# A change to a kernel

A Trainium2 kernel in Tile for eight cores. Each change is traced through the code before it is run; then its result is given, and at the end why.

## The inputs

From the reference program:

~~~python
kernel_name = 'mk_recurrent_d1_jaxref_r4_8e75fa'
~~~

The reference program's inputs, by name, type and shape, before any split over the cores:

~~~text
L0_attn_x: bfloat16 [8, 1024, 256]
L0_attn_Wq: bfloat16 [256, 256]
L0_attn_Wk: bfloat16 [256, 256]
L0_attn_Wv: bfloat16 [256, 256]
L0_attn_Wo: bfloat16 [256, 256]
L0_attn_rel_emb: bfloat16 [32, 16]
L0_ffn_router_weight: bfloat16 [8, 256]
L0_ffn_gate_up_proj: bfloat16 [8, 512, 256]
L0_ffn_down_proj: bfloat16 [8, 256, 256]
~~~

## The kernel

This version passes the check below. Lines that stand in the diff are not repeated here, as marked.

~~~python
import numpy as np
import ml_dtypes
from math import log
import concourse.bass as bass
# ... lines 5 to 16 stand in the diff
    return {
        "L0_attn_x": (MESH, None, None),
        "L0_ffn_gate_up_proj": (MESH, None, None),
        "L0_ffn_down_proj": (MESH, None, None),
    }
def _rope_table():
    inv = 1.0 / 10000.0 ** (np.arange(0, HD, 2, dtype=np.float32) / HD)
    fr = np.outer(np.arange(S, dtype=np.float32), inv)
    emb = np.concatenate([fr, fr], -1)
    blk = np.concatenate([np.cos(emb).T, np.sin(emb).T], 0)
    return np.tile(blk, (4, 1)).astype(np.float32)
def _buckets():
    rp = np.arange(256)
    large = 16 + (np.log(np.maximum(rp.astype(np.float32), 1.0) / np.float32(16)) / np.float32(log(8)) * np.float32(16)).astype(np.int32)
    return np.where(rp < 16, rp, np.minimum(large, 31))
def _bias_onehot():
    b = _buckets()
    o = np.zeros((33, 384), np.float32)
    for j in range(383):
        d = j - 127
        if d < 0:
            o[32, j] = 1.0
        else:
            o[b[d], j] += 1.0
            o[31, j] -= 1.0
    return o
# ... lines 43 to 85 stand in the diff
        VA = kp.tile([128, NT, H, 17], BF, name="VA")
        EB = kp.tile([128, H, 256], BF, name="EB")
        wall = kp.tile([128, 8, 1536], BF, name="wall")
# ... lines 89 to 274 stand in the diff
~~~

## The check

Each version is built for the chip and then run in the instruction-level simulator with its race detector on. The run must end, and the outputs must be finite and agree with the reference within bounds. A version can fail by a data race, a semaphore race, a deadlock, NaN or inf, wrong values, a read of memory that it has not written, or a refusal by the build. The simulator fills memory that was never written with NaN and refuses most reads of bytes that still belong to an earlier tile. Tile gives a tile its slot at its first write; tiles of one tag take their slots in the order in which the code first writes them, while other ready work may be reordered; a deadlock over slots is found when the kernel is built.

## Change 1, to the kernel above

~~~diff
--- before.py
+++ after.py
@@ -5,12 +5,16 @@
 from concourse import mybir
 F32 = mybir.dt.float32
 BF = mybir.dt.bfloat16
+I32 = mybir.dt.int32
+U32 = mybir.dt.uint32
 ACT = mybir.ActivationFunctionType
 ALU = mybir.AluOpType
 AX = mybir.AxisListType
 BFN = ml_dtypes.bfloat16
 S, D, H, HD, E, F = 1024, 256, 16, 16, 8, 256
 NT = S // 128
+NSL = 23
+RW = 258
 MESH = ("core_a", "core_b", "hbm")
 GROUP = [list(range(8))]
 def input_shard_spec():
@@ -43,43 +47,79 @@
 def _dupsum():
     r = np.arange(128)
     return ((r[:, None] // 32 == r[None] // 32) & (r[:, None] % 16 == r[None] % 16)).astype(np.float32)
+def _bf_consts():
+    i = np.eye(128, dtype=np.float32)
+    u = np.triu(np.ones((128, 128), np.float32), 1)
+    return np.concatenate([i, i[::-1], _dupsum(), u, np.ones((128, 128), np.float32)], 1).astype(BFN)
+def _row_ids():
+    t = np.arange(NT)[None, :, None] * 128 + np.arange(128)[:, None, None]
+    return (t + 1024 * np.arange(2)[None, None, :]).astype(np.int32)
+def _small_consts():
+    e = np.arange(8, dtype=np.float32)
+    t = np.arange(24, dtype=np.float32)
+    return np.tile(np.concatenate([e, t])[None], (128, 1)).astype(np.float32)
 def kernel(tc, ins, outs):
     nc = tc.nc
     x = ins["L0_attn_x"]
     out = outs[0]
-    c_id = nc.inline_tensor(np.eye(128, dtype=np.float32).astype(BFN), name="c_ident")
-    c_flip = nc.inline_tensor(np.eye(128, dtype=np.float32)[::-1].astype(BFN), name="c_flip")
+    c_bf = nc.inline_tensor(_bf_consts(), name="c_bf")
     c_rope = nc.inline_tensor(_rope_table(), name="c_rope")
     c_oh = nc.inline_tensor(_bias_onehot().astype(BFN), name="c_bias_onehot")
-    c_dup = nc.inline_tensor(_dupsum().astype(BFN), name="c_dupsum")
+    c_rid = nc.inline_tensor(_row_ids().reshape(128, 16), name="c_rid")
+    c_sm = nc.inline_tensor(_small_consts(), name="c_small")
     eb_dram = nc.dram_tensor("eb_scratch", [16, 384], BF)
-    with tc.sbuf_pool(name="const", bufs=1) as cp, tc.sbuf_pool(name="keep", bufs=1) as kp:
+    xg_d = nc.dram_tensor("xg_scratch", [NSL * 128, RW], BF)
+    y_d = nc.dram_tensor("y_scratch", [2 * S, D], BF)
+    with (
+        tc.sbuf_pool(name="const", bufs=1) as cp,
+        tc.sbuf_pool(name="keep", bufs=1) as kp,
+        tc.sbuf_pool(name="tmp", bufs=2) as tp,
+        tc.psum_pool(name="psS", bufs=2) as pS,
+        tc.psum_pool(name="psA", bufs=1) as pA,
+        tc.psum_pool(name="psM", bufs=3) as pM,
+    ):
+        def misc(dt=F32):
+            t = pM.tile([128, 512], F32, tag="m")
+            return t if dt == F32 else t[:].bitcast(BF)
         xb = kp.tile([128, NT, D], BF, name="xb")
-        nc.sync.dma_start(out=xb[:], in_=x[0].rearrange("(t p) d -> p t d", p=128))
-        ident = cp.tile([128, 128], BF, name="ident")
-        nc.scalar.dma_start(out=ident[:], in_=c_id[:, :])
-        flip = cp.tile([128, 128], BF, name="flip")
-        nc.scalar.dma_start(out=flip[:], in_=c_flip[:, :])
+        xr = x[0].rearrange("(t p) d -> p t d", p=128)
+        nc.sync.dma_start(out=xb[:, 0:4, :], in_=xr[:, 0:4, :])
+        nc.scalar.dma_start(out=xb[:, 4:8, :], in_=xr[:, 4:8, :])
+        cbf = cp.tile([128, 640], BF, name="cbf")
+        nc.sync.dma_start(out=cbf[:], in_=c_bf[:, :])
+        ident, flip, dup, utri, ones = (cbf[:, i * 128:(i + 1) * 128] for i in range(5))
         wraw = {}
         for nm in ("Wq", "Wk", "Wv", "Wo"):
-            w = cp.tile([128, 2, D], BF, name="w_" + nm)
-            (nc.scalar if nm in ("Wq", "Wv") else nc.sync).dma_start(out=w[:], in_=ins["L0_attn_" + nm][:, :].rearrange("(b p) n -> p b n", p=128))
-            wraw[nm] = w
+            wraw[nm] = cp.tile([128, 2, D], BF, name="w_" + nm)
+        def loadw(eng, nm):
+            eng.dma_start(out=wraw[nm][:], in_=ins["L0_attn_" + nm][:, :].rearrange("(b p) n -> p b n", p=128))
+        gu = cp.tile([128, 4, D], BF, name="gu")
+        nc.sync.dma_start(out=gu[:], in_=ins["L0_ffn_gate_up_proj"][0].rearrange("(b p) d -> p b d", p=128))
+        dn = cp.tile([128, 2, F], BF, name="dn")
+        nc.scalar.dma_start(out=dn[:], in_=ins["L0_ffn_down_proj"][0].rearrange("(b p) d -> p b d", p=128))
+        rw = cp.tile([E, D], BF, name="rw")
+        nc.scalar.dma_start(out=rw[:], in_=ins["L0_ffn_router_weight"][:, :])
+        loadw(nc.sync, "Wq")
+        loadw(nc.scalar, "Wk")
         rope = cp.tile([128, S], F32, name="rope")
         nc.sync.dma_start(out=rope[:], in_=c_rope[:, :])
-        dup = cp.tile([128, 128], BF, name="dup")
-        nc.scalar.dma_start(out=dup[:], in_=c_dup[:, :])
         oh = cp.tile([33, 384], BF, name="oh")
         nc.scalar.dma_start(out=oh[:], in_=c_oh[:, :])
         rel = cp.tile([33, H], BF, name="rel")
         nc.vector.memset(rel[:], -30000.0)
         nc.scalar.dma_start(out=rel[0:32, :], in_=ins["L0_attn_rel_emb"][:, :])
-        rw = cp.tile([E, D], BF, name="rw")
-        nc.scalar.dma_start(out=rw[:], in_=ins["L0_ffn_router_weight"][:, :])
-        gu = cp.tile([128, 4, D], BF, name="gu")
-        nc.sync.dma_start(out=gu[:], in_=ins["L0_ffn_gate_up_proj"][0].rearrange("(b p) d -> p b d", p=128))
-        dn = cp.tile([128, 2, F], BF, name="dn")
-        nc.sync.dma_start(out=dn[:], in_=ins["L0_ffn_down_proj"][0].rearrange("(b p) d -> p b d", p=128))
+        loadw(nc.sync, "Wv")
+        sm = cp.tile([128, 32], F32, name="sm")
+        nc.sync.dma_start(out=sm[:], in_=c_sm[:, :])
+        xn = kp.tile([128, NT, 2, RW], BF, name="xn")
+        rid = cp.tile([128, 16], I32, name="rid")
+        nc.sync.dma_start(out=rid[:], in_=c_rid[:, :])
+        loadw(nc.sync, "Wo")
+        fill = kp.tile([128, RW], BF, name="fill")
+        nc.gpsimd.memset(fill[:], 2.0)
+        nc.scalar.dma_start(out=xg_d[:, :].rearrange("(s p) d -> p s d", p=128), in_=fill[:].unsqueeze(1).to_broadcast([128, NSL, RW]))
+        for t in range(NT):
+            nc.gpsimd.tensor_copy(xn[:, t, :, 256:258].bitcast(I32), rid[:, 2 * t:2 * t + 2].unsqueeze(2))
         xnT = kp.tile([128, 2, S], BF, name="xnT")
         QT = [kp.tile([128, S], BF, name="QT%d" % g) for g in range(4)]
         KT = [kp.tile([128, S], BF, name="KT%d" % g) for g in range(4)]
@@ -89,186 +129,258 @@
         G = kp.tile([128, NT, D], F32, name="G")
         ctx = kp.tile([128, NT, D], BF, name="ctx")
         ymine = kp.tile([128, NT, D], BF, name="ymine")
-        with tc.psum_pool(name="ps1", bufs=2) as pp, tc.sbuf_pool(name="tmp1", bufs=2) as tp:
-            wmine = kp.tile([128, 1536], BF, name="wmine")
-            for db in range(2):
-                pt = pp.tile([128, 512], BF, tag="ptw")
-                for fb in range(4):
-                    nc.tensor.transpose(pt[:, fb * 128:(fb + 1) * 128], gu[:, fb, db * 128:(db + 1) * 128], ident[:])
-                nc.vector.tensor_copy(wmine[:, db * 512:(db + 1) * 512], pt[:])
-            pt = pp.tile([128, 512], BF, tag="ptw")
-            for fb in range(2):
-                for hb in range(2):
-                    nc.tensor.transpose(pt[:, fb * 256 + hb * 128: fb * 256 + hb * 128 + 128], dn[:, hb, fb * 128:(fb + 1) * 128], ident[:])
-            nc.vector.tensor_copy(wmine[:, 1024:1536], pt[:])
-            with tc.collective(replica_groups=GROUP, shared_outs=[wall[:]], sems=1) as cc:
-                (recv,) = cc.sems
-                cc.remote_dma_broadcast_einops(wall[:], wmine[:], remote_sem=recv, repeat="R p f -> S p R f")
-                cc.wait_inc(recv, 16, acquire=[wall[:]])
-            pb = pp.tile([128, 512], F32, tag="pa")
-            nc.tensor.matmul(pb[0:16, 0:384], lhsT=rel[:], rhs=oh[:], start=True, stop=True)
-            eb0 = tp.tile([16, 384], BF, name="eb0")
-            nc.scalar.activation(eb0[:], pb[0:16, 0:384], ACT.Exp)
-            nc.sync.dma_start(out=eb_dram[:, :], in_=eb0[:])
-            ebr = tp.tile([128, H, 256], BF, name="ebr", bufs=1)
-            nc.sync.dma_start(out=ebr[:], in_=bass.AP(eb_dram, 0, [[1, 128], [384, 16], [1, 256]]))
-            for h in range(0, H, 2):
-                pe = pp.tile([128, 512], F32, tag="pa")
-                nc.tensor.matmul(pe[:], lhsT=flip[:], rhs=ebr[:, h:h + 2, :].rearrange("p h c -> p (h c)"), start=True, stop=True)
-                nc.vector.tensor_copy(EB[:, h:h + 2, :].rearrange("p h c -> p (h c)"), pe[:])
-            st = tp.tile([128, NT, 6], F32, name="st")
-            mv = tp.tile([128, NT, 2], F32, name="mv")
-            for t in range(NT):
+        st = tp.tile([128, NT, 6], F32, name="st", bufs=1)
+        mv = tp.tile([128, NT, 2], F32, name="mv", bufs=1)
+        ve = tp.tile([128, NT], F32, name="ve", bufs=1)
+        mh = tp.tile([128, NT], F32, name="mh", bufs=1)
+        rstd = tp.tile([128, NT], F32, name="rstd", bufs=1)
+        nc.gpsimd.memset(mh[:], -0.5)
+        for hf in range(2):
+            ts = slice(4 * hf, 4 * hf + 4)
+            for t in range(4 * hf, 4 * hf + 4):
                 nc.vector.bn_stats(st[:, t, :], xb[:, t, :])
                 nc.vector.bn_aggr(mv[:, t, :], st[:, t, :])
-            ve = tp.tile([128, NT], F32, name="ve")
-            nc.vector.tensor_scalar(ve[:], mv[:, :, 1], 1e-5, None, ALU.add)
-            mh = tp.tile([128, NT], F32, name="mh")
-            nc.gpsimd.memset(mh[:], -0.5)
-            rstd = tp.tile([128, NT], F32, name="rstd")
-            nc.gpsimd.tensor_tensor(rstd[:], ve[:], mh[:], ALU.pow)
-            xn = tp.tile([128, NT, D], BF, name="xn")
+            nc.vector.tensor_scalar(ve[:, ts], mv[:, ts, 1], 1e-5, None, ALU.add)
+            nc.gpsimd.tensor_tensor(rstd[:, ts], ve[:, ts], mh[:, ts], ALU.pow)
+            for t in range(4 * hf, 4 * hf + 4):
+                nc.vector.tensor_scalar(xn[:, t, 0, 0:256], xb[:, t, :], mv[:, t, 0:1], rstd[:, t:t + 1], ALU.subtract, ALU.mult)
+                nc.gpsimd.tensor_copy(xn[:, t, 1, 0:256], xn[:, t, 0, 0:256])
+            for db in range(2):
+                px = misc(BF)
+                for i in range(4):
+                    nc.tensor.transpose(px[:, i * 128:(i + 1) * 128], xn[:, 4 * hf + i, 0, db * 128:(db + 1) * 128], ident)
+                nc.vector.tensor_copy(xnT[:, db, hf * 512:hf * 512 + 512], px[:, 0:512])
+        prt = misc(BF)
+        rwT = tp.tile([128, 2, E], BF, name="rwT", bufs=1)
+        for b in range(2):
+            nc.tensor.transpose(prt[:, b * 8:b * 8 + 8], rw[:, b * 128:(b + 1) * 128], ident[0:8, 0:8])
+        nc.vector.tensor_copy(rwT[:], prt[:, 0:16].rearrange("p (b e) -> p b e", b=2))
+        plg = misc()
+        for t in range(NT):
+            for b in range(2):
+                nc.tensor.matmul(plg[:, t * 8:t * 8 + 8], lhsT=xnT[:, b, t * 128:(t + 1) * 128], rhs=rwT[:, b, :], start=b == 0, stop=b == 1)
+        r1 = lambda shape, dt, nm: tp.tile(shape, dt, name=nm, bufs=1)
+        lg = r1([128, NT, E], F32, "lg")
+        nc.vector.tensor_copy(lg[:], plg[:, 0:64].rearrange("p (t e) -> p t e", t=NT))
+        srt = r1([128, NT, 8], F32, "srt")
+        ix = r1([128, NT, 8], U32, "ix")
+        for t in range(NT):
+            nc.vector.max(srt[:, t, :], lg[:, t, :])
+            nc.vector.max_index(ix[:, t, :], srt[:, t, :], lg[:, t, :])
+        ixf = r1([128, NT, 2], F32, "ixf")
+        nc.vector.tensor_copy(ixf[:], ix[:, :, 0:2])
+        pick = r1([128, NT, 2, E], BF, "pick")
+        nc.vector.tensor_tensor(pick[:].rearrange("p t k e -> p (t k) e"), ixf[:].rearrange("p t k -> p (t k)").unsqueeze(2).to_broadcast([128, 16, 8]),
+                                sm[:, 0:8].unsqueeze(1).to_broadcast([128, 16, 8]), ALU.is_equal)
+        both = r1([128, NT, E], BF, "both")
+        nc.vector.tensor_tensor(both[:], pick[:, :, 0, :], pick[:, :, 1, :], ALU.add)
+        prk = misc()
+        rk = prk[:, 0:72].rearrange("p (t e) -> p t e", e=8)
+        nc.tensor.matmul(rk[:, 0:8, :], lhsT=utri, rhs=both[:], start=True, stop=False, skip_group_check=True)
+        for t in range(NT):
+            nc.tensor.matmul(rk[:, t + 1:9, :], lhsT=ones, rhs=both[:, t, :].unsqueeze(1).to_broadcast([128, 8 - t, E]), start=False, stop=t == NT - 1, skip_group_check=True)
+        ni = r1([128, E], I32, "ni")
+        nc.vector.tensor_scalar(ni[:], rk[:, 8, :], 127.0, None, ALU.add)
+        ns = r1([128, E], I32, "ns")
+        nc.vector.tensor_scalar(ns[:], ni[:], 7, None, ALU.logical_shift_right)
+        nf = r1([128, E], F32, "nf")
+        nc.vector.tensor_copy(nf[:], ns[:])
+        one8 = r1([128, E], F32, "one8")
+        nc.gpsimd.memset(one8[:], 1.0)
+        end = r1([128, E], F32, "end")
+        nc.vector.tensor_tensor_scan(end[:], one8[:], nf[:], 0.0, ALU.mult, ALU.add)
+        beg = r1([128, E], F32, "beg")
+        nc.vector.tensor_tensor(beg[:], end[:], nf[:], ALU.subtract)
+        nc.vector.tensor_scalar(beg[:], beg[:], 128.0, None, ALU.mult)
+        slot = r1([128, NT, E], F32, "slot")
+        nc.vector.tensor_tensor(slot[:], rk[:, 0:8, :], beg[:].unsqueeze(1).to_broadcast([128, NT, E]), ALU.add)
+        sel = r1([128, NT, 2, E], F32, "sel")
+        nc.vector.tensor_tensor(sel[:], pick[:], slot[:].unsqueeze(2).to_broadcast([128, NT, 2, E]), ALU.mult)
+        sid = r1([128, NT, 2], F32, "sid")
+        nc.vector.tensor_reduce(sid[:], sel[:], AX.X, ALU.add)
+        sidx = r1([128, 16], U32, "sidx")
+        nc.vector.tensor_copy(sidx[:], sid[:].rearrange("p t k -> p (t k)"))
+        scat = []
+        for t in range(NT):
+            for k in range(2):
+                i = nc.gpsimd.indirect_dma_start(
+                    out=xg_d[:, :], out_offset=bass.IndirectOffsetOnAxis(ap=sidx[:, 2 * t + k:2 * t + k + 1], axis=0),
+                    in_=xn[:, t, k, :], in_offset=None)
+                for p in scat:
+                    tc.declare_no_dep(i.ins, p.ins, reason="slots are distinct")
+                scat.append(i)
+        cmpt = r1([128, 24, E], F32, "cmpt")
+        nc.vector.tensor_tensor(cmpt[:], end[:].unsqueeze(1).to_broadcast([128, 24, E]), sm[:, 8:32].unsqueeze(2).to_broadcast([128, 24, E]), ALU.is_le)
+        etf = r1([128, 24], F32, "etf")
+        nc.vector.tensor_reduce(etf[:], cmpt[:], AX.X, ALU.add)
+        eti = r1([128, 24], I32, "eti")
+        nc.vector.tensor_scalar(eti[:], etf[:], 7.0, None, ALU.min)
+        dd = r1([128, NT], F32, "dd")
+        nc.vector.tensor_tensor(dd[:], srt[:, :, 1], srt[:, :, 0], ALU.subtract)
+        ee = r1([128, NT], F32, "ee")
+        nc.scalar.activation(ee[:], dd[:], ACT.Exp)
+        wden = r1([128, NT], F32, "wden")
+        nc.vector.tensor_scalar(wden[:], ee[:], 2.0, 2.0, ALU.mult, ALU.add)
+        w1 = kp.tile([128, NT], F32, name="w1")
+        nc.vector.reciprocal(w1[:], wden[:])
+        w2 = kp.tile([128, NT], F32, name="w2")
+        nc.vector.tensor_tensor(w2[:], w1[:], ee[:], ALU.mult)
+        wmine = kp.tile([128, 1536], BF, name="wmine")
+        for db in range(2):
+            pt = misc(BF)
+            for fb in range(4):
+                nc.tensor.transpose(pt[:, fb * 128:(fb + 1) * 128], gu[:, fb, db * 128:(db + 1) * 128], ident)
+            nc.scalar.copy(wmine[:, db * 512:(db + 1) * 512], pt[:, 0:512])
+        pt = misc(BF)
+        for fb in range(2):
+            for hb in range(2):
+                nc.tensor.transpose(pt[:, fb * 256 + hb * 128: fb * 256 + hb * 128 + 128], dn[:, hb, fb * 128:(fb + 1) * 128], ident)
+        nc.scalar.copy(wmine[:, 1024:1536], pt[:, 0:512])
+        with tc.collective(replica_groups=GROUP, shared_outs=[wall[:]], sems=1) as cc:
+            (recv,) = cc.sems
+            cc.remote_dma_broadcast_einops(wall[:], wmine[:], remote_sem=recv, repeat="R p f -> S p R f")
+            cc.wait_inc(recv, 16, acquire=[wall[:]])
+        pb = misc()
+        nc.tensor.matmul(pb[0:16, 0:384], lhsT=rel[:], rhs=oh[:], start=True, stop=True)
+        eb0 = tp.tile([16, 384], BF, name="eb0", bufs=1)
+        nc.scalar.activation(eb0[:], pb[0:16, 0:384], ACT.Exp)
+        nc.sync.dma_start(out=eb_dram[:, :], in_=eb0[:])
+        ebr = tp.tile([128, H, 256], BF, name="ebr", bufs=1)
+        nc.sync.dma_start(out=ebr[:], in_=bass.AP(eb_dram, 0, [[1, 128], [384, 16], [1, 256]]))
+        def padded(nm):
+            wp = cp.tile([128, 2, H, 4, 8], BF, name="p_" + nm)
+            wv = wraw[nm][:].rearrange("p b (h u e) -> p b h u e", h=H, u=2)
+            for b in range(2):
+                nc.gpsimd.tensor_copy(wp[:, b, :, 0:2, :], wv[:, b])
+                nc.gpsimd.tensor_scalar(wp[:, b, :, 2, :], wv[:, b, :, 1, :], -1.0, 0.0, ALU.mult, ALU.add)
+                nc.gpsimd.tensor_copy(wp[:, b, :, 3, :], wv[:, b, :, 0, :])
+            return wp[:].rearrange("p b h u e -> p b (h u e)")
+        wqp, wkp = padded("Wq"), padded("Wk")
+        nc.gpsimd.memset(VA[:, :, :, 16:17], 1.0)
+        def qk(g, n):
+            sl = slice(n * 512, n * 512 + 512)
+            pq = misc()
+            for b in range(2):
+                nc.tensor.matmul(pq[:], lhsT=wqp[:, b, g * 128:(g + 1) * 128], rhs=xnT[:, b, sl], start=b == 0, stop=b == 1)
+            nc.vector.scalar_tensor_tensor(QT[g][:, sl], pq[:], 0.25, rope[:, sl], ALU.mult, ALU.mult)
+            pk = misc()
+            for b in range(2):
+                nc.tensor.matmul(pk[:], lhsT=wkp[:, b, g * 128:(g + 1) * 128], rhs=xnT[:, b, sl], start=b == 0, stop=b == 1)
+            ka = tp.tile([128, 512], BF, name="ka")
+            nc.vector.tensor_tensor(ka[:], pk[:], rope[:, sl], ALU.mult)
+            pd = misc()
+            nc.tensor.matmul(pd[:], lhsT=dup, rhs=ka[:], start=True, stop=True)
+            nc.scalar.copy(KT[g][:, sl], pd[:])
+        def vproj(t):
+            pv = misc()
+            for b in range(2):
+                nc.tensor.matmul(pv[:, 0:256], lhsT=xnT[:, b, t * 128:(t + 1) * 128], rhs=wraw["Wv"][:, b, :], start=b == 0, stop=b == 1)
+            nc.scalar.copy(VA[:, t, :, 0:16], pv[:, 0:256].rearrange("p (h e) -> p h e", h=H))
+        for n in range(2):
+            for t in range(4 * n, 4 * n + 4):
+                vproj(t)
+            for g in range(4):
+                qk(g, n)
+        for h in range(0, H, 2):
+            pe = misc()
+            nc.tensor.matmul(pe[:], lhsT=flip, rhs=ebr[:, h:h + 2, :].rearrange("p h c -> p (h c)"), start=True, stop=True)
+            nc.vector.tensor_copy(EB[:, h:h + 2, :].rearrange("p h c -> p (h c)"), pe[:])
+        yscat = []
+        with tc.high_priority(offset=0):
+            for pr in range(12):
+                nn = min(2, NSL - 2 * pr)
+                xgs = tp.tile([128, 2, RW], BF, tag="xgs", bufs=3)
+                nc.sync.dma_start(out=xgs[:, 0:nn, :], in_=xg_d[256 * pr:256 * pr + 128 * nn, :].rearrange("(s p) d -> p s d", p=128))
+                pt = misc(BF)
+                for i in range(nn):
+                    for db in range(2):
+                        nc.tensor.transpose(pt[:, (2 * i + db) * 128:(2 * i + db) * 128 + 128], xgs[:, i, db * 128:(db + 1) * 128], ident)
+                xgT = tp.tile([128, 4, 128], BF, tag="xgT", bufs=2)
+                nc.vector.tensor_copy(xgT[:, 0:2 * nn, :], pt[:, 0:256 * nn].rearrange("p (i q) -> p i q", q=128))
+                py = misc()
+                ysb = tp.tile([128, 2, D], BF, tag="ysb", bufs=3)
+                for i in range(nn):
+                    ti = 2 * pr + i
+                    wst = tp.tile([128, 1536], BF, tag="wst", bufs=3)
+                    er = nc.sync.value_load(eti[0:1, ti:ti + 1], min_val=0, max_val=7)
+                    nc.sync.dma_start(out=wst[:], in_=wall[:, bass.ds(er, 1), :].rearrange("p o f -> p (o f)"))
+                    pg = misc()
+                    for fb in range(4):
+                        for b in range(2):
+                            nc.tensor.matmul(pg[:, fb * 128:(fb + 1) * 128], lhsT=wst[:, b * 512 + fb * 128: b * 512 + fb * 128 + 128], rhs=xgT[:, 2 * i + b, :], start=b == 0, stop=b == 1)
+                    th = tp.tile([128, 256], BF, tag="th", bufs=2)
+                    nc.scalar.activation(th[:], pg[:, 0:256], ACT.Tanh, scale=0.5)
+                    ga = tp.tile([128, 256], F32, tag="ga", bufs=2)
+                    nc.vector.scalar_tensor_tensor(ga[:], th[:], 1.0, pg[:, 0:256], ALU.add, ALU.mult)
+                    hT = tp.tile([128, 2, 128], BF, tag="hT", bufs=2)
+                    nc.vector.tensor_tensor(hT[:].rearrange("p b q -> p (b q)"), ga[:], pg[:, 256:512], ALU.mult)
+                    for fb in range(2):
+                        nc.tensor.matmul(py[:, 256 * i:256 * i + 256], lhsT=hT[:, fb, :], rhs=wst[:, 1024 + fb * 256:1024 + fb * 256 + 256], start=fb == 0, stop=fb == 1)
+                nc.vector.tensor_copy(ysb[:, 0:nn, :], py[:, 0:256 * nn].rearrange("p (i d) -> p i d", i=nn))
+                for i in range(nn):
+                    w = nc.gpsimd.indirect_dma_start(
+                        out=y_d[:, :], out_offset=bass.IndirectOffsetOnAxis(ap=xgs[:, i, 256:258].bitcast(U32), axis=0),
+                        in_=ysb[:, i, :], in_offset=None, bounds_check=2 * S - 1, oob_is_err=False)
+                    for p in yscat:
+                        tc.declare_no_dep(w.ins, p.ins, reason="rows are distinct")
+                    yscat.append(w)
+            yy = kp.tile([128, 2, NT, D], BF, name="yy")
+            for k in range(2):
+                nc.sync.dma_start(out=yy[:, k], in_=y_d[k * S:(k + 1) * S, :].rearrange("(t p) d -> p t d", p=128))
             for t in range(NT):
-                nc.vector.tensor_scalar(xn[:, t, :], xb[:, t, :], mv[:, t, 0:1], rstd[:, t:t + 1], ALU.subtract, ALU.mult)
-            for db in range(2):
-                px = pp.tile([128, S], BF, tag="px")
-                for t in range(NT):
-                    nc.tensor.transpose(px[:, t * 128:(t + 1) * 128], xn[:, t, db * 128:(db + 1) * 128], ident[:])
-                nc.vector.tensor_copy(xnT[:, db, :], px[:])
-            def padded(nm):
-                wp = cp.tile([128, 2, H, 4, 8], BF, name="p_" + nm)
-                wv = wraw[nm][:].rearrange("p b (h u e) -> p b h u e", h=H, u=2)
+                z1 = tp.tile([128, D], F32, tag="z1")
+                nc.vector.tensor_scalar(z1[:], yy[:, 0, t, :], w1[:, t:t + 1], None, ALU.mult)
+                z = tp.tile([128, D], F32, tag="z")
+                nc.vector.scalar_tensor_tensor(z[:], yy[:, 1, t, :], w2[:, t:t + 1], z1[:], ALU.mult, ALU.add)
+                tz = tp.tile([128, D], F32, tag="tz")
+                nc.scalar.activation(tz[:], z[:], ACT.Tanh, scale=0.5)
+                nc.vector.scalar_tensor_tensor(G[:, t, :], tz[:], 1.0, z[:], ALU.add, ALU.mult)
+        for qb in (1, 0):
+            for g in range(4):
+                acc = pA.tile([128, 4, 4, 17], F32, tag="acc")
+                first = True
+                for kt in range(4 * qb + 4):
+                    q0 = max(kt * 128, qb * 512)
+                    w = qb * 512 + 512 - q0
+                    c0 = q0 - kt * 128
+                    for pr in range(2):
+                        s = pS.tile([128, 2, 512], F32, tag="s")
+                        for jj in range(2):
+                            j = pr * 2 + jj
+                            nc.tensor.matmul(s[:, jj, 0:w], lhsT=KT[g][32 * j:32 * j + 32, kt * 128:(kt + 1) * 128], rhs=QT[g][32 * j:32 * j + 32, q0:q0 + w], start=True, stop=True)
+                        P = tp.tile([128, 2, 512], BF, tag="P", bufs=6)
+                        nc.scalar.activation(P[:, :, 0:w], s[:, :, 0:w], ACT.Exp)
+                        if c0 < 256:
+                            nw = min(256 - c0, w)
+                            h0 = 4 * g + 2 * pr
+                            nc.vector.tensor_tensor(P[:, :, 0:nw], P[:, :, 0:nw], EB[:, h0:h0 + 2, c0:c0 + nw], ALU.mult)
+                        for jj in range(2):
+                            j = pr * 2 + jj
+                            for qt in range(4):
+                                qa = qb * 512 + qt * 128
+                                if qa < q0:
+                                    continue
+                                nc.tensor.matmul(acc[:, qt, j, :], lhsT=P[:, jj, qa - q0: qa - q0 + 128], rhs=VA[:, kt, 4 * g + j, :], start=first, stop=(kt == qb * 4 + qt), skip_group_check=True)
+                                first = False
+                rec = tp.tile([128, 4, 4], F32, tag="rec")
+                nc.vector.reciprocal(rec[:], acc[:, :, :, 16])
+                nc.vector.tensor_tensor(ctx[:, 4 * qb:4 * qb + 4, 64 * g:64 * g + 64].rearrange("p t (j e) -> p t j e", j=4), acc[:, :, :, 0:16], rec[:].unsqueeze(3).to_broadcast([128, 4, 4, 16]), ALU.mult)
+            for qt in range(4):
+                t = qb * 4 + qt
+                pcb = misc(BF)
                 for b in range(2):
-                    nc.gpsimd.tensor_copy(wp[:, b, :, 0:2, :], wv[:, b])
-                    nc.gpsimd.tensor_scalar(wp[:, b, :, 2, :], wv[:, b, :, 1, :], -1.0, 0.0, ALU.mult, ALU.add)
-                    nc.gpsimd.tensor_copy(wp[:, b, :, 3, :], wv[:, b, :, 0, :])
-                return wp[:].rearrange("p b h u e -> p b (h u e)")
-            wqp, wkp = padded("Wq"), padded("Wk")
-            for g in range(4):
-                for n in range(2):
-                    sl = slice(n * 512, n * 512 + 512)
-                    pq = pp.tile([128, 512], F32, tag="pa")
-                    for b in range(2):
-                        nc.tensor.matmul(pq[:], lhsT=wqp[:, b, g * 128:(g + 1) * 128], rhs=xnT[:, b, sl], start=b == 0, stop=b == 1)
-                    nc.vector.scalar_tensor_tensor(QT[g][:, sl], pq[:], 0.25, rope[:, sl], ALU.mult, ALU.mult)
-                    pk = pp.tile([128, 512], F32, tag="pa")
-                    for b in range(2):
-                        nc.tensor.matmul(pk[:], lhsT=wkp[:, b, g * 128:(g + 1) * 128], rhs=xnT[:, b, sl], start=b == 0, stop=b == 1)
-                    ka = tp.tile([128, 512], BF, name="ka")
-                    nc.vector.tensor_tensor(ka[:], pk[:], rope[:, sl], ALU.mult)
-                    pd = pp.tile([128, 512], F32, tag="pd")
-                    nc.tensor.matmul(pd[:], lhsT=dup[:], rhs=ka[:], start=True, stop=True)
-                    nc.scalar.copy(KT[g][:, sl], pd[:])
-            nc.gpsimd.memset(VA[:, :, :, 16:17], 1.0)
-            for t in range(NT):
-                pv = pp.tile([128, 512], F32, tag="pa")
+                    nc.tensor.transpose(pcb[:, b * 128:(b + 1) * 128], ctx[:, t, b * 128:(b + 1) * 128], ident)
+                cT = tp.tile([128, 2, 128], BF, tag="cT")
+                nc.vector.tensor_copy(cT[:], pcb[:, 0:256].rearrange("p (b q) -> p b q", b=2))
+                ps = misc()
                 for b in range(2):
-                    nc.tensor.matmul(pv[:, 0:256], lhsT=xnT[:, b, t * 128:(t + 1) * 128], rhs=wraw["Wv"][:, b, :], start=b == 0, stop=b == 1)
-                nc.scalar.copy(VA[:, t, :, 0:16], pv[:, 0:256].rearrange("p (h e) -> p h e", h=H))
-            prt = pp.tile([128, 512], BF, tag="ptw")
-            rwT = tp.tile([128, 2, E], BF, name="rwT")
-            for b in range(2):
-                nc.tensor.transpose(prt[:, b * 8:b * 8 + 8], rw[:, b * 128:(b + 1) * 128], ident[0:8, 0:8])
-            nc.vector.tensor_copy(rwT[:], prt[:, 0:16].rearrange("p (b e) -> p b e", b=2))
-            plg = pp.tile([128, 512], F32, tag="pa")
-            for t in range(NT):
-                for b in range(2):
-                    nc.tensor.matmul(plg[:, t * 8:t * 8 + 8], lhsT=xnT[:, b, t * 128:(t + 1) * 128], rhs=rwT[:, b, :], start=b == 0, stop=b == 1)
-            lg = tp.tile([128, NT, E], F32, name="lg")
-            nc.vector.tensor_copy(lg[:], plg[:, 0:64].rearrange("p (t e) -> p t e", t=NT))
-            srt = tp.tile([128, NT, 8], F32, name="srt")
-            for t in range(NT):
-                nc.vector.max(srt[:, t, :], lg[:, t, :])
-            mk = tp.tile([128, NT, E], F32, name="mk")
-            nc.vector.tensor_tensor(mk[:], lg[:], srt[:, :, 1:2].to_broadcast([128, NT, E]), ALU.is_ge)
-            dl = tp.tile([128, NT, E], F32, name="dl")
-            nc.vector.tensor_tensor(dl[:], lg[:], srt[:, :, 0:1].to_broadcast([128, NT, E]), ALU.subtract)
-            ex = tp.tile([128, NT, E], F32, name="ex")
-            nc.scalar.activation(ex[:], dl[:], ACT.Exp)
-            wun = tp.tile([128, NT, E], F32, name="wun")
-            nc.vector.tensor_tensor(wun[:], ex[:], mk[:], ALU.mult)
-            sm = tp.tile([128, NT], F32, name="sm")
-            nc.vector.tensor_reduce(sm[:], wun[:], AX.X, ALU.add)
-            rs = tp.tile([128, NT], F32, name="rs")
-            nc.vector.reciprocal(rs[:], sm[:])
-            wgt = kp.tile([128, NT, E], F32, name="wgt")
-            nc.vector.tensor_tensor(wgt[:], wun[:], rs[:].unsqueeze(2).to_broadcast([128, NT, E]), ALU.mult)
-        with tc.psum_pool(name="ps2", bufs=2) as pp, tc.sbuf_pool(name="tmp2", bufs=3) as tp:
-            for tb in range(2):
-                sl = slice(tb * 512, tb * 512 + 512)
-                for e in range(E):
-                    hT = tp.tile([128, 2, 512], BF, tag="hT")
-                    for fb in range(2):
-                        pg = pp.tile([128, 512], F32, tag="pg")
-                        pu = pp.tile([128, 512], F32, tag="pu")
-                        for b in range(2):
-                            nc.tensor.matmul(pg[:], lhsT=wall[:, e, b * 512 + fb * 128: b * 512 + fb * 128 + 128], rhs=xnT[:, b, sl], start=b == 0, stop=b == 1)
-                        for b in range(2):
-                            nc.tensor.matmul(pu[:], lhsT=wall[:, e, b * 512 + 256 + fb * 128: b * 512 + 256 + fb * 128 + 128], rhs=xnT[:, b, sl], start=b == 0, stop=b == 1)
-                        sg = tp.tile([128, 512], F32, tag="sg")
-                        nc.scalar.activation(sg[:], pg[:], ACT.Silu)
-                        nc.vector.tensor_tensor(hT[:, fb, :], sg[:], pu[:], ALU.mult)
-                    for q in range(4):
-                        t = tb * 4 + q
-                        py = pp.tile([128, 256], F32, tag="py")
-                        for fb in range(2):
-                            nc.tensor.matmul(py[:], lhsT=hT[:, fb, q * 128:(q + 1) * 128], rhs=wall[:, e, 1024 + fb * 256: 1024 + fb * 256 + 256], start=fb == 0, stop=fb == 1)
-                        if e == 0:
-                            nc.vector.tensor_scalar(G[:, t, :], py[:], wgt[:, t, e:e + 1], None, ALU.mult)
-                        else:
-                            nc.vector.scalar_tensor_tensor(G[:, t, :], py[:], wgt[:, t, e:e + 1], G[:, t, :], ALU.mult, ALU.add)
-                for q in range(4):
-                    t = tb * 4 + q
-                    nc.scalar.activation(G[:, t, :], G[:, t, :], ACT.Silu)
-        with tc.psum_pool(name="ps3", bufs=1) as pp, tc.sbuf_pool(name="tmp3", bufs=3) as tp:
-            for qb in (0, 1):
-                for g in range(4):
-                    acc = pp.tile([128, 4, 4, 17], F32, tag="acc", bufs=1)
-                    first = True
-                    for kt in range(4 * qb + 4):
-                        q0 = max(kt * 128, qb * 512)
-                        w = qb * 512 + 512 - q0
-                        c0 = q0 - kt * 128
-                        for pr in range(2):
-                            s = pp.tile([128, 2, 512], F32, tag="s", bufs=3)
-                            for jj in range(2):
-                                j = pr * 2 + jj
-                                nc.tensor.matmul(s[:, jj, 0:w], lhsT=KT[g][32 * j:32 * j + 32, kt * 128:(kt + 1) * 128], rhs=QT[g][32 * j:32 * j + 32, q0:q0 + w], start=True, stop=True)
-                            P = tp.tile([128, 2, 512], BF, tag="P", bufs=4)
-                            nc.scalar.activation(P[:, :, 0:w], s[:, :, 0:w], ACT.Exp)
-                            if c0 < 256:
-                                nw = min(256 - c0, w)
-                                h0 = 4 * g + 2 * pr
-                                nc.vector.tensor_tensor(P[:, :, 0:nw], P[:, :, 0:nw], EB[:, h0:h0 + 2, c0:c0 + nw], ALU.mult)
-                            for jj in range(2):
-                                j = pr * 2 + jj
-                                for qt in range(4):
-                                    qa = qb * 512 + qt * 128
-                                    if qa < q0:
-                                        continue
-                                    nc.tensor.matmul(acc[:, qt, j, :], lhsT=P[:, jj, qa - q0: qa - q0 + 128], rhs=VA[:, kt, 4 * g + j, :], start=first, stop=(kt == qb * 4 + qt), skip_group_check=True)
-                                    first = False
-                    rec = tp.tile([128, 4, 4], F32, tag="rec")
-                    nc.vector.reciprocal(rec[:], acc[:, :, :, 16])
-                    nc.vector.tensor_tensor(ctx[:, 4 * qb:4 * qb + 4, 64 * g:64 * g + 64].rearrange("p t (j e) -> p t j e", j=4), acc[:, :, :, 0:16], rec[:].unsqueeze(3).to_broadcast([128, 4, 4, 16]), ALU.mult)
-                for qt in range(4):
-                    t = qb * 4 + qt
-                    pc = pp.tile([128, 512], F32, tag="misc", bufs=1)
-                    pcb = pc[:].bitcast(BF)
-                    for b in range(2):
-                        nc.tensor.transpose(pcb[:, b * 128:(b + 1) * 128], ctx[:, t, b * 128:(b + 1) * 128], ident[:])
-                    cT = tp.tile([128, 2, 128], BF, tag="cT")
-                    nc.vector.tensor_copy(cT[:], pcb[:, 0:256].rearrange("p (b q) -> p b q", b=2))
-                    ps = pp.tile([128, 512], F32, tag="misc", bufs=1)
-                    for b in range(2):
-                        nc.tensor.matmul(ps[:, 0:256], lhsT=cT[:, b, :], rhs=wraw["Wo"][:, b, :], start=b == 0, stop=b == 1)
-                    sg = tp.tile([128, 256], F32, tag="sgf")
-                    nc.vector.tensor_tensor(sg[:], ps[:, 0:256], G[:, t, :], ALU.mult)
-                    nc.vector.tensor_tensor(ymine[:, t, :], sg[:], xb[:, t, :], ALU.add)
-        with tc.sbuf_pool(name="fin", bufs=1) as fp:
-            yall = fp.tile([128, 8, NT * D], BF, name="yall")
-            with tc.collective(replica_groups=GROUP, shared_outs=[yall[:]], sems=1) as cc:
-                (recv,) = cc.sems
-                cc.remote_dma_broadcast_einops(yall[:], ymine[:].rearrange("p t d -> p (t d)"), remote_sem=recv, repeat="R p f -> S p R f")
-                cc.wait_inc(recv, 16, acquire=[yall[:]])
-            nc.sync.dma_start(out=out[:, :, :].rearrange("r (t p) d -> p r t d", p=128), in_=yall[:].rearrange("p r (t d) -> p r t d", t=NT))
+                    nc.tensor.matmul(ps[:, 0:256], lhsT=cT[:, b, :], rhs=wraw["Wo"][:, b, :], start=b == 0, stop=b == 1)
+                sg = tp.tile([128, 256], F32, tag="sgf")
+                nc.vector.scalar_tensor_tensor(sg[:], ps[:, 0:256], 0.5, G[:, t, :], ALU.mult, ALU.mult)
+                nc.vector.tensor_tensor(ymine[:, t, :], sg[:], xb[:, t, :], ALU.add)
+        yall = kp.tile([128, 8, NT * D], BF, name="yall")
+        with tc.collective(replica_groups=GROUP, shared_outs=[yall[:]], sems=1) as cc:
+            (recv,) = cc.sems
+            cc.remote_dma_broadcast_einops(yall[:], ymine[:].rearrange("p t d -> p (t d)"), remote_sem=recv, repeat="R p f -> S p R f")
+            cc.wait_inc(recv, 16, acquire=[yall[:]])
+        nc.sync.dma_start(out=out[:, :, :].rearrange("r (t p) d -> p r t d", p=128), in_=yall[:].rearrange("p r (t d) -> p r t d", t=NT))
~~~

### Trace

1. The diff, hunk by hunk.
 - Header: adds `I32`, `U32`, `NSL = 23`, `RW = 258`.
 - Constants: one packed bf16 tensor (identity, flip, dup, upper triangle, ones), row ids, and small iotas.
 - Pools: all are now open together. PSUM has `psS` (2 bufs), `psA` (1) and `psM` (3, tag "m"). DRAM scratch `xg_d` [2944, 258] and `y_d` [2048, 256] is new.
 - Loads: reordered over the sync and scalar queues. `xn` becomes [128, 8, 2, 258], with an int32 row id in its last two columns.
 - Routing: dense weighting is replaced by rank, slot and indirect scatter.
 - Experts: dense loops are replaced by 23 gathered blocks, with a runtime expert index and a scatter into `y_d`.
 - Activations: Silu becomes Tanh. Attention runs `qb in (1, 0)`. `yall` moves into `kp`.

2. PSUM space. `s` [128,2,512] F32 takes two banks, times 2 bufs is 4. `acc` is 4·4·17·4 = 1088 B, so 1 bank. Tag "m" takes 3. The sum is 8, exactly the PSUM that the Trainium skill gives.

3. SBUF space, since pools no longer follow one another.
 - `cp`: 1280+4096+2048+1024+512+4096+768+32+128+64+4096 = 18144 B.
 - `kp`: `xb` 4096, `xn` 8256, `fill` 516, `xnT` 4096, QT and KT 16384, `VA` 4352, `EB` 8192, `wall` 24576, `G` 8192, `ctx` and `ymine` 8192, `w1`/`w2` 64, `wmine` 3072, `yy` 8192, `yall` 32768. Total 130948.
 - `tp`: small routing tiles about 3744, `eb0` 768, `ebr` 8192, `ka` 2048, `xgs` 3096, `xgT` 2048, `ysb` 3072, `wst` 9216, `th` 1024, `ga` 2048, `hT` 1024, `z1`/`z`/`tz` 6144, `P` 12288, `rec` 128, `cT` 1024, `sg` 2048. Total 57912.
 - Sum 207004 B, against about 208 KiB usable. Rounding adds about 100 B. It fits with almost 6 KB left.

4. Constants and names. `ident, flip, dup, utri, ones` unpack five 128-column slices of the 640-column `cbf`. Their uses drop the `[:]`, and `ident[0:8, 0:8]` slices again. `wraw` tiles are all loaded by `loadw` before `padded`, `vproj` and the output projection read them.

5. Row ids. `xn[:, t, :, 256:258].bitcast(I32)` starts at byte 512 of a 516-byte row. Both are multiples of 4, so the shape is [128,2,1], matching `rid[:, 2t:2t+2].unsqueeze(2)`. The value is 128t + p + 1024k, at most 2047, exact in fp32. Columns 0:256 are written for k=0 by VectorE and for k=1 by the GpSimd copy. All 258 columns are therefore written before a scatter.

6. Rank accumulation. Does `start=False` on a column that the first matmul never wrote go wrong? `rk[:, 0:8, :]` with `start=True` clears the whole bank's bits and sets columns 0–63. Trip t=0 writes `rk[:, 1:9, :]`: columns 8–63 add, and 64–71 find clear bits and overwrite. Trip t=3 adds into 4:9, five blocks, and the broadcast is 8−3 = 5. Trip t=7 adds into 8:9, one block. Column block 8 ends as the total count. This is the first idiom the Trainium skill's PSUM page describes.

7. Slots. `ni` = count + 127, shifted right by 7, is ceil(count/128). At most floor((2048 + 8·127)/128) = 23 blocks exist, equal to `NSL`. The scan gives inclusive ends, and `beg` is (end − n)·128. `sid` sums pick·slot over experts, at most 2943, exact in F32. The two picks of a token are different experts, so all 2048 slots differ. `sel` uses three free dimensions, the same operand rank as the old `ctx` multiply, legal for this instruction.

8. Scatter into `xg_d`. Is the fill ordered before the scatters, given `declare_no_dep`? The declared pairs are only scatter against scatter, and the fill is not in `scat`. The loads of `xgs` are not named either, so their edges to the fill and the scatters are left in place. Whether the tracker keeps every earlier scatter as a writer once a later one covers the same range is builder behaviour not printed. The loop over all of `scat` is consistent with a tracker that keeps them. The point remains the riskiest, but no line shows an edge missing.

9. Padding rows. `fill` of 2.0 is 0x4000, so the index word is 0x40004000, far above `bounds_check=2 * S - 1` = 2047, and `oob_is_err=False` drops it. Their data is finite 2.0, so no NaN enters the blocks. Every (token, k) has one real slot, so all 2048 rows of `y_d` are written before `yy` reads them.

10. Expert index. `cmpt` is end_e ≤ t, summed: the number of finished experts, hence the block's expert. It is 8 past the last used block, clipped to 7 by `ALU.min`. `value_load` runs on sync, and the DMA using `er` is on sync also. `wall` reads follow `wait_inc(recv, 16, acquire=[wall[:]])`.

11. Expert block by hand.
 - pr=0: nn=2, and four transposes fill `pt` columns 0–511. A middle pr=6 reads rows 1536–1791. The last, pr=11, has nn=1, rows 2816–2943, and `xgT[:, 0:2, :]` is written and read.
 - `pg` columns 0–255 are the gate and 256–511 the up part, by the packing of `wmine`. Each VectorE operation has one PSUM input: `ga` takes `th` and `pg`, and the `hT` product takes `ga` and `pg`.
 - `py` for i=1 starts in the same bank only after i=0's group has ended. Its clear touches bits, not data.

12. Slots of tag "m". `py` is created before `pg` but first written after it. The order is `pt`, `pg0`, `py`, `pg1`. `pg1` needs one free slot: `pt` releases its own after the copy to `xgT`, which does not depend on `py`. The next `pt` needs one free slot too: `pg0` releases its own after `hT`. Within `qk`, `pq`, `pk` and `pd` release in turn. During routing, `prk` holds one slot until `slot[:]` is computed, and later tiles have the other two. Attention's `pcb` follows all expert tiles in code, while scores use `pS` and `pA`, so no cycle forms. `xgs`, `ysb` and `wst` with 3 bufs are released by scatters and matmuls that wait only for earlier work.

13. Algebra. `ga` = (tanh(g/2)+1)·g = 2·silu(g). `w1` = 1/(2+2e) halves it, with e = exp(l2−l1), and `w2` = w1·e. The top-two softmax weights result. `G` = 2·silu(z), and the last step multiplies by 0.5. The bf16 `th`, `ysb` and `y_d` add roundings near 2^-9, small beside bf16 inputs.

14. Top two. `srt` is descending, and `max_index` gives matching positions into `ix`. `ixf` takes the first two, compared with `sm[:, 0:8]` = 0..7. An exact tie in fp32 logits is improbable.

15. Attention order. `qb` reversed touches only disjoint halves of `ctx` and `ymine`. `first` resets per `acc`, one bank each time, freed after `rec` and the `ctx` product.

16. Weighing. No certain fault was met: banks, bytes, counts, indices and scaling agree. The riskiest new access is the `xgs` load of rows left by sixteen scatters declared independent of each other. It is closed as far as printed by `declare_no_dep(i.ins, p.ins, ...)`, which names only scatter pairs. The same holds for `yy` after `yscat`. If something fails, it would most likely be a race there. The forecast is a pass.

Verdict before the run: it passes the check (chance of passing: 77 in 100).

### Result

The version passed the check.

## Why change 1 passed

A near version read memory that it had not written, or went out of bounds:

~~~text
concourse.bass_interp.WorkerFailure: Worker process crashed during simulation: 1 (exit code 1), 7 (exit code 1)
Worker 1 raised RuntimeError: Attempt to read data for sbuf tensor xn_139 (id: 19) accessed memory that's partially uninitialized
(The other workers' errors are in this exception's `raised`, and on stderr.)
~~~

From that version to this one:

~~~diff
--- before.py
+++ after.py
@@ -15,5 +15,5 @@
 NT = S // 128
 NSL = 23
-RW = 260
+RW = 258
 MESH = ("core_a", "core_b", "hbm")
 GROUP = [list(range(8))]
~~~

The version passes, and the near run shows one place where it could easily have failed: every byte of an `xn` row that a scatter reads must have a writer. The scatter source is `in_=xn[:, t, k, :]`, the whole row of `RW` bf16 columns. Its writers are named by fixed bounds. `xn[:, t, 0, 0:256]` and the GpSimd copy `xn[:, t, 1, 0:256]` fill the first 256 columns, and `xn[:, t, :, 256:258].bitcast(I32)` puts a four-byte row id in two more. With `RW = 258` those writers cover the row exactly, for both values of `k` and all eight `t`.

With `RW = 260` the bounds stay the same, so columns 258 and 259 of all sixteen rows per partition have no writer. The message fits: `xn_139` is "partially uninitialized". It does not name the reading instruction; by the code it is the scatter, because the only other readers of `xn`, the transposes and the GpSimd copy, read only `0:256`.

`fill` has the same width, but its memset covers the whole tile, so widening it leaves no gap. The index that later steers the `y_d` scatter, `xgs[:, i, 256:258]`, lies inside the written part.

The deciding rule, that a scatter's read of its source may not touch unwritten bytes, comes from the check and the message; the coverage comes from the code.

On a chip. No chip run of this version is shown, and a pass in the simulator leaves that open.

The trace in hindsight. The forecast was right. Step 5 decided it: "All 258 columns are therefore written before a scatter" is the condition that the near version breaks. Step 16 nevertheless ranked the `xgs` load as the riskiest access, not the `xn` row. The recounted figures hold, among them 207004 B of tiles, eight PSUM banks, 23 blocks and rows 2816–2943. Trace steps: none is false.

Steps 8 and 16 rested on a guess about the dependency tracker. The pass settles for the simulator that the fill, the scatters and the later loads are ordered, and for the build that the "m" slots do not deadlock. Step 14 left logit ties at "improbable"; the pass speaks only for these inputs.

To carry over. When a row gains appended columns and a DMA then reads the full row, compare the row width with the union of the slices written into it, for every copy of the row. A width held in a named constant and writers held in literal bounds can drift apart.
